# A change to a kernel

A Trainium2 kernel in Tile for eight cores. Each change is traced through the code before it is run; then its result is given, and at the end why.

## The inputs

From the reference program:

~~~python
kernel_name = 'mk_conv_seq_d1_conv_nchw128_3ff15c'
_drawn_inputs = setup_float32
def setup_float32(seed: int = 0):
    np.random.seed(seed)
    _w = jnp.asarray
    def _rec_inputs():
        import jax
        import jax.numpy as jnp
        _gk = jax.random.key(0)
        x = -9.26e-05 + 0.9999 * jax.random.normal(jax.random.fold_in(_gk, 1), (8, 128, 192, 192), jnp.float32)
        return x
    x = _rec_inputs()
    def _L0_conv_setup():
        import jax, jax.numpy as jnp
        import numpy as np
        DN = ('NCHW', 'OIHW', 'NCHW')
        def fake_quant(x, bits):
            qmax = float(2 ** (bits - 1) - 1)
            scale = jnp.maximum(jnp.max(jnp.abs(x)) / qmax, 1e-08)
            q = jnp.clip(jnp.round(x / scale), -qmax - 1.0, qmax) * scale
            return x + jax.lax.stop_gradient(q - x)
        def qconv(x, w, b, groups, pad):
            xq = fake_quant(x, 8)
            wq = fake_quant(w, 4)
            y = jax.lax.conv_general_dilated(xq, wq, window_strides=(1, 1), padding=[(pad, pad), (pad, pad)], feature_group_count=groups, dimension_numbers=DN)
            return y + b[None, :, None, None]
        key = jax.random.key(0)
        ks = jax.random.split(key, 9)
        B, C, H, W = (8, 128, 192, 192)
        x = jax.random.normal(ks[0], (B, C, H, W), dtype=jnp.float32)
        s3 = 1.0 / np.sqrt(9.0)
        s1 = 1.0 / np.sqrt(float(C))
        w1 = jax.random.uniform(ks[1], (C, 1, 3, 3), jnp.float32, -s3, s3)
        b1 = jax.random.uniform(ks[2], (C,), jnp.float32, -s3, s3)
        p1 = jax.random.uniform(ks[3], (C, C, 1, 1), jnp.float32, -s1, s1)
        pb1 = jax.random.uniform(ks[4], (C,), jnp.float32, -s1, s1)
        w2 = jax.random.uniform(ks[5], (C, 1, 3, 3), jnp.float32, -s3, s3)
        b2 = jax.random.uniform(ks[6], (C,), jnp.float32, -s3, s3)
        p2 = jax.random.uniform(ks[7], (C, C, 1, 1), jnp.float32, -s1, s1)
        pb2 = jax.random.uniform(ks[8], (C,), jnp.float32, -s1, s1)
        return {'x': x, 'w1': w1, 'b1': b1, 'p1': p1, 'pb1': pb1, 'w2': w2, 'b2': b2, 'p2': p2, 'pb2': pb2}
    _L0_conv_all = _L0_conv_setup()
    _L0_conv_in = {k: v for k, v in _L0_conv_all.items() if k in ('w1', 'b1', 'p1', 'pb1', 'w2', 'b2', 'p2', 'pb2', )}
    del _L0_conv_all
    return {
        "x": x,
        "L0_conv_w1": _L0_conv_in["w1"],
        "L0_conv_b1": _L0_conv_in["b1"],
        "L0_conv_p1": _L0_conv_in["p1"],
        "L0_conv_pb1": _L0_conv_in["pb1"],
        "L0_conv_w2": _L0_conv_in["w2"],
        "L0_conv_b2": _L0_conv_in["b2"],
        "L0_conv_p2": _L0_conv_in["p2"],
        "L0_conv_pb2": _L0_conv_in["pb2"],
    }
def setup_float32(seed=0):
    import zlib
    import numpy as np
    out = dict(_drawn_inputs(seed))
    spreads = {}
    factors = {'L0_conv_b1': 3.1, 'L0_conv_pb1': 7.097}
    for name, (base, spread) in spreads.items():
        noise = np.random.default_rng([zlib.crc32(name.encode()), seed]).standard_normal(out[name].shape)
        drawn = base * np.exp(spread * noise) if base else spread * noise
        out[name] = jnp.asarray(drawn.astype(out[name].dtype))
    for name, factor in factors.items():
        out[name] = (out[name] * factor).astype(out[name].dtype)
    return out
def setup_inputs():
    return {k: jnp.asarray(v).astype(jnp.bfloat16) for k, v in setup_float32(0).items()}
~~~

## The kernel

This version passes the check below.

~~~python
from contextlib import ExitStack
from concourse.kernels.custom_comms.operand import get_peer_info
from concourse.libnrt import ArmIdentity
from concourse.masks import make_identity
from concourse import mybir
DT = mybir.dt
ALU = mybir.AluOpType
AF = mybir.ActivationFunctionType
AX = mybir.AxisListType
F16, F32, BF16 = DT.float16, DT.float32, DT.bfloat16
GROUP = [list(range(8))]
OFF = 1536.0
MAGIC = 12582912.0
NS = 6
NW = 18
NWS = 2
UN = 2
PW = 66
WIN = 34 * PW
def input_shard_spec():
    return {"x": (("core_a", "core_b", "hbm"), None, None, None)}
LINKS = ((2, 3, 6, 7), (4, 5), (1,))
MOVE = (7.4, 7.4, 3.7)
STORE = 4.37
AHEAD = 3.2
PARTS = ((0, 1536, 3072, 6144),) + ((0, 6144),) * (NS - 1)
READY = ((0.0, 1.3, 5.8),) + tuple((8.6 + 6.5 * s,) for s in range(1, NS))
def unit_schedule():
    share = [[(b - a) / 6144 for a, b in zip(p, p[1:])] for p in PARTS]
    link = {r: k for k, ranks in enumerate(LINKS) for r in ranks}
    todo = [sorted(((r, s) for r in ranks for s in range(NS)), key=lambda u: u[::-1]) for ranks in LINKS]
    total = [len(q) for q in todo]
    slots = [(0.0, ("w", w)) for w in range(NWS)]
    slots += [(READY[s][-1] - 1.0, ("y", s)) for s in range(NS)]
    waiting = [(rdy, "own", s, p) for s in range(NS) for p, rdy in enumerate(READY[s])]
    legs = {r: [] for r in link}
    plan, slot_of, left, busy, credit = [], {}, {}, 0.0, 0.0
    step = 0.05
    for i in range(6000):
        t = i * step
        for slot in sorted(x for x in slots if x[0] <= t):
            opened = [k for k in range(3) if todo[k]]
            if not opened:
                break
            slots.remove(slot)
            work = [sum(w for r in LINKS[k] for _, _, _, w in legs[r]) * MOVE[k] for k in range(3)]
            lag = [(total[k] - len(todo[k])) / total[k] for k in range(3)]
            if t == 0.0:
                k = 2 if len(todo[2]) == total[2] else 0
            elif todo[0] and (work[0] < 16.0 or opened == [0]):
                k = 0
            else:
                k = min((k for k in opened if k), key=lambda k: lag[k], default=0)
            u = todo[k].pop(0)
            slot_of[u] = slot[1]
            plan.append(("grant", u, None))
            credit = max(t, busy if t else t) + 0.6
            for p, rdy in enumerate(READY[u[1]]):
                legs[u[0]].append([max(credit, rdy + 0.4), u, p, share[u[1]][p]])
        for k, ranks in enumerate(LINKS):
            active = [legs[r][0] for r in ranks if legs[r] and legs[r][0][0] <= t]
            for leg in active:
                leg[3] -= step / MOVE[k] / len(active)
                if leg[3] <= 0.0:
                    legs[leg[1][0]].pop(0)
                    waiting.append((t + 0.2, "rem", leg[1], leg[2]))
        waiting.sort()
        while waiting and waiting[0][0] <= t and busy - t <= AHEAD:
            _, kind, u, p = waiting.pop(0)
            plan.append((kind, u, p))
            s = u if kind == "own" else u[1]
            busy = max(busy, t + 1.1) + STORE * share[s][p]
            left[kind, u] = left.get((kind, u), len(share[s])) - 1
            if not left[kind, u]:
                slots.append((busy + 0.6, slot_of[u] if kind == "rem" else ("x", u)))
    assert len(slot_of) == sum(total) and not waiting
    return plan, slot_of
def kernel(tc, ins, outs):
    nc = tc.nc
    V, S, G, PE = nc.vector, nc.scalar, nc.gpsimd, nc.tensor
    x, out = ins["x"], outs[0]
    with ExitStack() as es:
        xp = es.enter_context(tc.sbuf_pool(name="xp", bufs=1))
        yp = es.enter_context(tc.sbuf_pool(name="yp", bufs=1))
        wpool = es.enter_context(tc.sbuf_pool(name="wp", bufs=1))
        tp = es.enter_context(tc.sbuf_pool(name="tp", bufs=2))
        cp = es.enter_context(tc.sbuf_pool(name="cp", bufs=1))
        pp = es.enter_context(tc.psum_pool(name="pp", bufs=1))
        xb = xp.tile([128, NS * 6144], BF16, name="x")
        xg = xb[:].rearrange("p (r c) -> p r c", c=192)
        Y = [yp.tile([128, 3, 2048], F16, name=f"y{s}") for s in range(NS)]
        wins = [wpool.tile([128, 34, PW], F16, name=f"win{i}") for i in range(2)]
        wsl = [wpool.tile([128, 6144], BF16, name=f"wsl{i}") for i in range(NWS)]
        PA = [pp.tile([128, 3, 512], F32, name=f"pa{i}") for i in range(2)]
        PB = [pp.tile([128, 512], F32, name=f"pb{i}") for i in range(2)]
        def bank(b, g):
            return PA[b][:, g, :] if g < 3 else PB[b][:]
        got = [cp.tile([128, 8, 1], F32, name=f"got{i}") for i in range(4)]
        plan, slot_of = unit_schedule()
        units = sorted(slot_of, key=lambda u: (u[1], u[0]))
        cc = es.enter_context(
            tc.collective(
                replica_groups=GROUP,
                shared_outs=[g[:] for g in got] + [xb[:]] + [t[:] for t in Y] + [t[:] for t in wsl],
                sems=4 + NS + sum(len(PARTS[u[1]]) - 1 for u in units),
            )
        )
        credit = cc.sems[4 : 4 + NS]
        legs = [(u, p) for u in units for p in range(len(PARTS[u[1]]) - 1)]
        arrival = {leg: cc.sems[4 + NS + i] for i, leg in enumerate(legs)}
        ENG = mybir.EngineType
        vsched = lambda: tc.manual_schedule(engines={ENG.DVE, ENG.PE})
        wn = cp.tile([128, 2, 9], BF16, name="wn")
        pn = cp.tile([128, 2, 128], BF16, name="pn")
        bn = cp.tile([128, 4], BF16, name="bn")
        for i, nm in enumerate(("L0_conv_w1", "L0_conv_w2")):
            S.dma_start(out=wn[:, i, :], in_=ins[nm][:, :, :, :].rearrange("c o h w -> c (o h w)"))
        for i, nm in enumerate(("L0_conv_p1", "L0_conv_p2")):
            S.dma_start(out=pn[:, i, :], in_=ins[nm][:, :, :, :].rearrange("c i h w -> c (i h w)"))
        for i, nm in enumerate(("L0_conv_b1", "L0_conv_pb1", "L0_conv_b2", "L0_conv_pb2")):
            G.dma_start(out=bn[:, i : i + 1], in_=ins[nm][:].rearrange("(c o) -> c o", o=1))
        xflat = x[0, :, :, :].rearrange("c h w -> c (h w)")
        widths = [1024, 2048] + [3072] * 9 + [1536] * 3 + [1024, 512]
        pieces = [(sum(widths[:n]), w) for n, w in enumerate(widths)]
        for o, w in pieces:
            nc.sync.dma_start(out=xb[:, o : o + w], in_=xflat[:, o : o + w])
        ctr = [0]
        def sc(w=1, dt=F32):
            ctr[0] += 1
            return cp.tile([128, w], dt, name=f"sc{ctr[0]}")
        def ident_op(out, in_, scale=1.0, bias=0.0):
            S.activation(out, in_, AF.Identity, scale=scale, bias=bias)
        acc = cp.tile([128, 2048], F16, name="acc")
        ident = cp.tile([128, 128], F16, name="ident")
        make_identity(nc, ident[:])
        identb = cp.tile([128, 128], BF16, name="identb")
        G.tensor_copy(identb[:], ident[:])
        i32 = cp.tile([128, 32], F16, name="i32")
        G.tensor_tensor(i32[:], ident[:, 0:32], ident[:, 32:64], ALU.add)
        G.tensor_tensor(i32[:], i32[:], ident[:, 64:96], ALU.add)
        G.tensor_tensor(i32[:], i32[:], ident[:, 96:128], ALU.add)
        ones = cp.tile([1, 128], F32, name="ones")
        G.memset(ones[:], 1.0)
        onesb = cp.tile([8, 128], BF16, name="onesb")
        G.memset(onesb[:], 1.0)
        sel = cp.tile([128, 4, 4, 32], BF16, name="sel")
        for t in range(4):
            G.tensor_copy(sel[:, :, t, :], ident[:].rearrange("p (g c) -> p g c", g=4))
        rowT = cp.tile([128, NS, 194], F16, name="rowT")
        rowB = cp.tile([128, NS, 194], F16, name="rowB")
        Ds = cp.tile([128, 9, 32], F16, name="Ds")
        G.memset(Ds[:], 0.0)
        G.memset(wins[1][:], OFF)
        G.memset(rowT[:], OFF)
        G.memset(rowB[:], OFF)
        mx = cp.tile([128, 8], BF16, name="mx")
        mxa = cp.tile([128, 8], F32, name="mxa")
        m8, m8r = cp.tile([8, 1], F32, name="m8"), cp.tile([8, 128], BF16, name="m8r")
        sw, rsw, bsc, bsk = sc(4), sc(4), sc(4), sc(4)
        wf = cp.tile([128, 2, 9], F32, name="wf")
        wq = cp.tile([128, 2, 9], F32, name="wq")
        pf = cp.tile([128, 2, 128], F32, name="pf")
        pq = cp.tile([128, 2, 128], F16, name="pq")
        bw = cp.tile([128, 4], BF16, name="bw")
        D = [cp.tile([128, 9, 32], F16, name=f"D{i}") for i in range(2)]
        Wp = [cp.tile([128, 4, 128], F16, name=f"Wp{i}") for i in range(2)]
        Wps = cp.tile([128, 4, 128], F16, name="Wps")
        bL = cp.tile([128, 4, 4], F32, name="bL")
        nW = [sc(4) for _ in range(2)]
        nP = sc(2)
        wsum, psm = sc(2), sc(2)
        prep = cp.tile([128, 4, 4, 32], F16, name="prep")
        def weights_a():
            for i in range(2):
                V.tensor_reduce(mx[:, 2 * i : 2 * i + 1], wn[:, i, :], AX.X, ALU.max, apply_absolute_value=True)
                V.tensor_reduce(mx[:, 2 * i + 1 : 2 * i + 2], pn[:, i, :], AX.X, ALU.max, apply_absolute_value=True)
            V.tensor_reduce(mx[:, 4:8], bn[:].rearrange("p (a b) -> p a b", b=1), AX.X, ALU.max, apply_absolute_value=True)
            PE.matmul(PB[0][0:8, 0:128], mx[:], identb[:], start=True, stop=True)
        def weights_b():
            V.tensor_reduce(m8[:], PB[0][0:8, 0:128], AX.X, ALU.max)
            V.tensor_scalar(m8r[:], onesb[:], m8[:, 0:1], None, ALU.mult)
            PE.matmul(PB[1][:, 0:8], m8r[:], identb[0:8, 0:8], start=True, stop=True)
        def weights_c():
            V.tensor_copy(mxa[:], PB[1][:, 0:8])
            V.tensor_scalar(sw[:], mxa[:, 0:4], 1.0 / 7.0, 1e-8, ALU.mult, ALU.max)
            V.reciprocal(rsw[:], sw[:])
            V.tensor_tensor(bsc[:], mxa[:, 4:8], rsw[:], ALU.mult)
            V.tensor_scalar(bsk[:], bsc[:], 2.0 / 57000.0, None, ALU.mult)
            V.tensor_scalar(bsk[:, 1:2], bsc[:, 1:2], 2.0 / 60000.0, None, ALU.mult)
            for i in range(2):
                G.tensor_scalar(wf[:, i, :], wn[:, i, :], rsw[:, 2 * i : 2 * i + 1], MAGIC, ALU.mult, ALU.add)
                G.tensor_scalar(wq[:, i, :], wf[:, i, :], MAGIC, None, ALU.subtract)
                G.tensor_scalar(pf[:, i, :], pn[:, i, :], rsw[:, 2 * i + 1 : 2 * i + 2], MAGIC, ALU.mult, ALU.add)
                G.tensor_scalar(pq[:, i, :], pf[:, i, :], MAGIC, None, ALU.subtract)
                G.tensor_tensor(
                    D[i][:],
                    wq[:, i, :].rearrange("p (a o) -> p a o", o=1).to_broadcast([128, 9, 32]),
                    i32[:].rearrange("p (o c) -> p o c", o=1).to_broadcast([128, 9, 32]),
                    ALU.mult,
                )
                G.tensor_copy(bw[:, 2 * i : 2 * i + 1], bn[:, 2 * i : 2 * i + 1])
                for t in range(4):
                    G.tensor_copy(prep[:, :, t, :], pq[:, i, :].rearrange("p (g c) -> p g c", g=4))
                for g in range(4):
                    PE.matmul(
                        PA[0][:, i, 128 * g : 128 * g + 128],
                        prep[:, g, :, :].rearrange("p t c -> p (t c)"),
                        ident[:],
                        start=True,
                        stop=True,
                    )
        def weights_d():
            for i in range(2):
                V.tensor_reduce(wsum[:, i : i + 1], wq[:, i, :], AX.X, ALU.add)
                V.tensor_reduce(psm[:, i : i + 1], pq[:, i, :], AX.X, ALU.add)
                G.tensor_copy(bw[:, 2 * i + 1 : 2 * i + 2], wsum[:, i : i + 1])
            for g in range(4):
                PE.matmul(
                    PA[1][:, 0, 4 * g : 4 * g + 4],
                    sel[:, g, :, :].rearrange("p t c -> p (t c)"),
                    bw[:],
                    start=True,
                    stop=True,
                )
        def warm(n, src, to=PA[0][:, 0, :]):
            w = identb if src.dtype == BF16 else ident
            for _ in range(n):
                PE.matmul(to, w[:], src[:, 0:512], start=True, stop=True)
        accb = wsl[0][:, 0:3072]
        absx = {}
        def vmax2(a, b):
            V.tensor_tensor(a, a, b, ALU.max)
        def absolute(n):
            o, w = pieces[n]
            src = xb[:, o : o + w]
            if n < 2:
                t = accb[:, o : o + w]
            else:
                t = Y[o // 6144][:].rearrange("p a b -> p (a b)")[:, o % 6144 : o % 6144 + w].bitcast(BF16)
            if n in (4, 5, 7, 8, 10, 12, 13):
                S.activation(t, src, AF.Abs)
            else:
                V.tensor_scalar(t.bitcast(DT.uint16), src.bitcast(DT.uint16), 0x7FFF, None, ALU.bitwise_and)
            absx[n] = t
        def halve(n):
            vmax2(absx[n][:, 0:1536], absx[n][:, 1536:3072])
        def gather(n):
            w = min(pieces[n][1], 1536)
            vmax2(accb[:, 0:w], absx[n][:, 0:w])
            if n > 8:
                warm((10, 8, 6, 4, 4, 3, 2)[n - 9], absx[n], PA[1][:, 2, :])
        with vsched():
            for _ in range(45):
                PE.matmul(PA[1][:, 2, 0:128], ident[:], ident[:], start=True, stop=True)
            for n in (4, 5, 7, 8, 10, 12, 13):
                absolute(n)
            absolute(0)
            absolute(1)
            absolute(2)
            vmax2(accb[:, 0:1536], accb[:, 1536:3072])
            halve(2)
            absolute(3)
            gather(2)
            halve(3)
            weights_a()
            gather(3)
            halve(4)
            weights_b()
            absolute(6)
            gather(4)
            halve(5)
            halve(6)
            weights_c()
            gather(5)
            gather(6)
            halve(7)
            absolute(9)
            gather(7)
            halve(8)
            halve(9)
            gather(8)
            absolute(11)
            gather(9)
            weights_d()
            halve(10)
            gather(11)
            gather(10)
            absolute(14)
            gather(12)
            absolute(15)
            gather(13)
            gather(14)
            vmax2(accb[:, 0:512], accb[:, 512:1024])
            vmax2(accb[:, 1024:1536], absx[15])
            vmax2(accb[:, 0:512], accb[:, 1024:1536])
        for i in range(2):
            ident_op(Wp[i][:].rearrange("p g c -> p (g c)"), PA[0][:, i, :])
        ident_op(bL[:].rearrange("p g c -> p (g c)"), PA[1][:, 0, 0:16])
        for i in range(2):
            ident_op(nW[i][:], bL[:, :, 2 * i + 1], scale=-OFF)
        ident_op(nP[:], psm[:], scale=-OFF)
        def allmax(i, src, width):
            loc, one, res = cp.tile([128, 1], src.dtype, name=f"loc{i}"), cp.tile([128, 1], F32, name=f"one{i}"), sc()
            idn = ident if src.dtype == F16 else identb
            while width > 256:
                width //= 2
                V.tensor_tensor(src[:, 0:width], src[:, 0:width], src[:, width : 2 * width], ALU.max)
            V.tensor_reduce(loc[:], src[:, 0:width], AX.X, ALU.max)
            PE.matmul(PB[0][:, 0:128], loc[:].to_broadcast([128, 128]), idn[:], start=True, stop=True)
            V.tensor_reduce(one[:], PB[0][:, 0:128], AX.X, ALU.max)
            warm(10 if i % 2 else 0, src)
            cc.remote_dma_broadcast_einops(got[i][:], one[:], remote_sem=cc.sems[i], repeat="R p f -> S p R f")
            cc.wait_inc(cc.sems[i], 16, acquire=[got[i][:]])
            V.tensor_reduce(res[:], got[i][:].rearrange("p r f -> p (r f)"), AX.X, ALU.max)
            return res
        def unscale(p, s_in, col):
            u, un = sc(), sc()
            G.tensor_scalar(u[:], p[:], s_in[:, 0:1], sw[:, col : col + 1], ALU.mult, ALU.mult)
            G.tensor_scalar(un[:], u[:], 1.0 / 127.0, None, ALU.mult)
            return u, un
        def next_scale(i, u, un, width):
            sn, rn, q = sc(), sc(), sc()
            M = allmax(i, acc[:], width)
            V.tensor_scalar(sn[:], M[:], un[:, 0:1], 1e-8, ALU.mult, ALU.max)
            V.reciprocal(rn[:], sn[:])
            V.tensor_tensor(q[:], rn[:], u[:], ALU.mult)
            return sn, rn, q
        wp512 = Wp[1][:].rearrange("p g c -> p (g c)")
        def dw_scales(i, r_in):
            t, k, ra, bb = sc(), sc(), sc(), sc(4)
            def steps(vop, waiton, fill, ds_free):
                b = vop(V.tensor_scalar(t[:], bsk[:, 2 * i : 2 * i + 1], r_in[:, 0:1], 16002.0 / 57000.0, ALU.mult, ALU.add))
                fill(0)
                waiton(b)
                tb, kb = t[:].bitcast(DT.uint32), k[:].bitcast(DT.uint32)
                b = vop(V.tensor_scalar(tb, tb, 0x7F800000, None, ALU.bitwise_and))
                fill(1)
                waiton(b)
                b = vop(V.tensor_scalar(kb, tb, -1.0, float(0x7F000000), ALU.mult, ALU.add))
                fill(2)
                waiton(b)
                ds_free()
                vop(V.tensor_scalar(Ds[:].rearrange("p a b -> p (a b)"), D[i][:].rearrange("p a b -> p (a b)"), k[:, 0:1], None, ALU.mult))
                fill(3)
                a = vop(V.tensor_tensor(ra[:], r_in[:], rsw[:, 2 * i : 2 * i + 1], ALU.mult))
                waiton(a)
                a = vop(V.scalar_tensor_tensor(bb[:], bL[:, :, 2 * i], ra[:, 0:1], nW[i][:], ALU.mult, ALU.add))
                waiton(a)
                return vop(V.tensor_scalar(bb[:], bb[:], k[:, 0:1], None, ALU.mult))
            return t, k, bb, [t, k, ra, bb, r_in, rsw, bsk, bL, nW[i], D[i], Ds], steps
        def quant(eng, out, in_, q):
            return eng.tensor_scalar(out, in_, q[:, 0:1], OFF, ALU.mult, ALU.add)
        def dw_stage(i, scales, fill_0, fill_v, fill_g, ins_used, rows):
            _, k, bias, chain, steps = scales
            sems = {e: tc.alloc_semaphore(f"dw{i}_{e}") for e in ("pe", "act", "dve", "fv", "fg")}
            masks = [tp.tile([128, 2048], F16, name="scr") for _ in range(2)]
            vcount = [0]
            def vop(inst):
                inst.then_inc(sems["dve"], 1)
                vcount[0] += 1
                return vcount[0]
            def waiton(v):
                V.wait_ge(sems["dve"], v)
            def taps(b, lo, hi):
                for t in range(lo, hi):
                    for g in range(4):
                        for c in range(4):
                            mm = PE.matmul(
                                bank(b, g)[32 * c : 32 * c + 32, :],
                                Ds[32 * g : 32 * g + 32, t, :],
                                wins[b][32 * g : 32 * g + 32, 8 * c + t // 3 : 8 * c + t // 3 + 8, t % 3 : t % 3 + 64],
                                start=(t == 0),
                                stop=(t == 8),
                                tile_position=(32 * g, 32 * c),
                                skip_group_check=True,
                            )
                            if c == 3 and t == 8:
                                mm.then_inc(sems["pe"], 1)
            done = {}
            with tc.tile_critical(done=done):
                for g in range(4):
                    PE.matmul(bank(1, g), ident[:], wp512, start=True, stop=True)
                with nc.Fori(0, NW // 2, engines=[ENG.PE], head_slot={ENG.PE: 164}) as it:
                    taps(1, 6, 9)
                    for b in range(2):
                        PE.wait_ge(sems["fg"], it * 2 + b + 1)
                        PE.wait_ge(sems["fv"], it * 2 + b + 1)
                        PE.wait_ge(sems["act"], it * 8 + 4 * b + 4)
                        taps(b, 0, 6 if b else 9)
                taps(1, 6, 9)
                PE.wait_ge(sems["act"], 4 * (NW - 1) + 8)
                warm(20, wp512)
                last = [0]
                S.sem_inc(sems["act"], 8)
                ready = steps(vop, waiton, lambda part: fill_0(part, vop, waiton, sems), lambda: V.wait_ge(sems["pe"], 4))
                V.wait_ge(sems["pe"], 4)
                fill_v(1, vop, waiton).then_inc(sems["fv"], 1)
                S.wait_ge(sems["dve"], ready)
                for n in range(NW):
                    s, j, b = n // 3, n % 3, n % 2
                    for g in range(4):
                        S.wait_ge(sems["pe"], 4 * n + g + 5)
                        if g == 0 and n + 1 < NW:
                            S.wait_ge(sems["fv"], n + 2)
                            S.wait_ge(sems["fg"], n + 2)
                        S.activation(
                            Y[s][:, j, 512 * g : 512 * g + 512], bank(b, g), AF.Identity, bias=bias[:, g : g + 1]
                        ).then_inc(sems["act"], 1)
                fill_0(4, vop, waiton, sems)
                for n in range(1, NW):
                    G.wait_ge(sems["pe"], 4 * n)
                    fill_g(n).then_inc(sems["fg"], 1)
                tmax = {}
                tmask = {}
                def vmax(n):
                    V.wait_ge(sems["dve"], tmask[n])
                    m = masks[n % 2][:]
                    if n == 0:
                        tmax[n] = vop(V.tensor_copy(acc[:], m))
                    else:
                        V.wait_ge(sems["dve"], tmax[n - 1])
                        tmax[n] = vop(V.tensor_tensor(acc[:], acc[:], m, ALU.max))
                def absmask(out, in_):
                    return vop(
                        V.tensor_scalar(out.bitcast(DT.uint16), in_.bitcast(DT.uint16), 0x7FFF, None, ALU.bitwise_and)
                    )
                def fold(lo, hi, other):
                    last[0] = vop(V.tensor_tensor(acc[:, lo:hi], acc[:, lo:hi], other, ALU.max))
                NF = NW - 4
                for n in range(NF):
                    s, j = n // 3, n % 3
                    V.wait_ge(sems["pe"], 4 * (n + 2))
                    fill_v(n + 2, vop, waiton).then_inc(sems["fv"], 1)
                    if n:
                        vmax(n - 1)
                    V.wait_ge(sems["act"], 4 * (n + 1) + 8)
                    tmask[n] = absmask(masks[n % 2][:], Y[s][:, j, :])
                for n in range(NF, NW):
                    m, y = masks[n % 2], Y[n // 3][:, n % 3, :]
                    if n + 2 < NW:
                        V.wait_ge(sems["pe"], 4 * (n + 2))
                        fill_v(n + 2, vop, waiton).then_inc(sems["fv"], 1)
                    if n == NF:
                        vmax(NF - 1)
                        waiton(tmax[NF - 1])
                        fold(0, 1024, acc[:, 1024:2048])
                    if n < NW - 1:
                        if n == NW - 2:
                            V.wait_ge(sems["act"], 4 * n + 2 + 8)
                            absmask(m[:, 0:1024], y[:, 0:1024])
                            V.wait_ge(sems["act"], 4 * n + 4 + 8)
                            tm = absmask(m[:, 1024:2048], y[:, 1024:2048])
                        else:
                            V.wait_ge(sems["act"], 4 * (n + 1) + 8)
                            tm = absmask(m[:], y)
                        waiton(tm)
                        tm = vop(V.tensor_tensor(m[:, 0:1024], m[:, 0:1024], m[:, 1024:2048], ALU.max))
                        waiton(max(tm, last[0]))
                        fold(0, 1024, m[:, 0:1024])
                        continue
                    V.wait_ge(sems["act"], 4 * n + 2 + 8)
                    tm = absmask(m[:, 0:1024], y[:, 0:1024])
                    waiton(max(tm, last[0]))
                    fold(0, 512, acc[:, 512:1024])
                    tm = vop(V.tensor_tensor(m[:, 0:512], m[:, 0:512], m[:, 512:1024], ALU.max))
                    waiton(max(tm, last[0]))
                    fold(0, 512, m[:, 0:512])
                    V.wait_ge(sems["act"], 4 * n + 4 + 8)
                    tm = absmask(m[:, 1024:2048], y[:, 1024:2048])
                    waiton(max(tm, last[0]))
                    tm = vop(V.tensor_tensor(m[:, 1024:1536], m[:, 1024:1536], m[:, 1536:2048], ALU.max))
                    waiton(tm)
                    fold(0, 512, m[:, 1024:1536])
                done[sems["pe"], 4 * NW + 4] = [*wins, *PA, *PB, Ds, Wp[1], ident]
                done[sems["act"], 4 * NW + 8] = [*Y, *PA, *PB, bias]
                done[sems["dve"], vcount[0]] = [*Y, acc, *masks, *rows, *chain]
                done[sems["fv"], NW] = [*wins, *ins_used]
                done[sems["fg"], NW] = [*wins, *ins_used]
        def colrange(j):
            return max(0, 64 * j - 1), min(192, 64 * j + 65)
        def fill_x(eng, n, lo, hi):
            s, j, b = n // 3, n % 3, n % 2
            c0, c1 = colrange(j)
            r0, r1 = max(32 * s - 1 + lo, 0), min(32 * s - 1 + hi, 192)
            a, e = c0 - (64 * j - 1), c1 - (64 * j - 1)
            return quant(eng, wins[b][:, r0 - 32 * s + 1 : r1 - 32 * s + 1, a:e], xg[:, r0:r1, c0:c1], rx)
        def pads(eng, n):
            s, j, b = n // 3, n % 3, n % 2
            lo, hi = int(s == 0), 34 - int(s == NS - 1)
            if j == 0:
                eng.memset(wins[b][:, lo:hi, 0:1], OFF)
            if j == 2:
                eng.memset(wins[b][:, lo:hi, PW - 1 : PW], OFF)
            if s == 0:
                eng.memset(wins[b][:, 0, :], OFF)
            if s == NS - 1:
                eng.memset(wins[b][:, 33, :], OFF)
        SPLIT = 24
        pads(G, 0)
        sx, rx = sc(), sc()
        with vsched():
            Mx = allmax(0, accb, 512)
            V.tensor_scalar(sx[:], Mx[:], 1.0 / 127.0, 1e-8, ALU.mult, ALU.max)
            V.reciprocal(rx[:], sx[:])
        def fill_x0(part, vop, waiton, sems):
            if part == 4:
                fill_x(G, 0, 19, 34).then_inc(sems["fg"], 1)
                return
            f = fill_x(V, 0, (0, 5, 10, 15)[part], (5, 10, 15, 19)[part])
            if part == 3:
                f.then_inc(sems["fv"], 1)
            else:
                vop(f)
        def fill_xg(n):
            pads(G, n)
            return fill_x(G, n, 0, SPLIT)
        scales1 = dw_scales(0, rx)
        dw_stage(0, scales1, fill_x0, lambda n, vop, waiton: fill_x(V, n, SPLIT, 34), fill_xg, [xb, rx], [xb])
        u1, un1 = unscale(scales1[0], sx, 0)
        def pw_mm(s, j, dst, W, ts=range(4)):
            for g in range(4):
                for i, t in enumerate(ts):
                    PE.matmul(
                        dst[i],
                        W[32 * t : 32 * t + 32, g, :],
                        Y[s][32 * t : 32 * t + 32, j, 512 * g : 512 * g + 512],
                        start=(g == 0),
                        stop=(g == 3),
                        tile_position=(32 * t, 0),
                        skip_group_check=True,
                    )
        with vsched():
            s1, r1, q1 = next_scale(1, u1, un1, 512)
            p2, k2, ra2, bias2 = sc(), sc(), sc(), sc()
            def quant_part(i):
                y = Y[0][:, 0, 512 * i : 512 * i + 512]
                quant(V, y, y, q1)
            V.tensor_scalar(p2[:], bsk[:, 1:2], r1[:, 0:1], 227584.0 / 60000.0, ALU.mult, ALU.add)
            quant_part(0)
            pb = p2[:].bitcast(DT.uint32)
            V.tensor_scalar(pb, pb, 0x7F800000, None, ALU.bitwise_and)
            V.tensor_tensor(ra2[:], r1[:], rsw[:, 1:2], ALU.mult)
            quant_part(1)
            V.tensor_scalar(k2[:].bitcast(DT.uint32), pb, -1.0, float(0x7F000000), ALU.mult, ALU.add)
            V.scalar_tensor_tensor(bias2[:], bn[:, 1:2], ra2[:, 0:1], nP[:, 0:1], ALU.mult, ALU.add)
            quant_part(2)
            V.tensor_scalar(
                Wps[:].rearrange("p g c -> p (g c)"), Wp[0][:].rearrange("p g c -> p (g c)"), k2[:, 0:1], None, ALU.mult
            )
            quant_part(3)
            V.tensor_scalar(bias2[:], bias2[:], k2[:, 0:1], None, ALU.mult)
            u2, un2 = unscale(p2, s1, 1)
            quant(V, Y[0][:, 1, :], Y[0][:, 1, :], q1)
            def c_max(n):
                y = Y[n // 3][:, n % 3, :]
                if n == 0:
                    V.tensor_copy(acc[:], y)
                else:
                    V.tensor_tensor(acc[:], acc[:], y, ALU.max)
            for n in range(NW):
                s, j, b = n // 3, n % 3, n % 2
                y = Y[s][:, j, :]
                if n > 1 and n not in (5, 11):
                    quant(G, y, y, q1)
                m = n + 3
                if m in (5, 11):
                    quant(V, Y[m // 3][:, m % 3, :], Y[m // 3][:, m % 3, :], q1)
                pw_mm(s, j, [bank(b, t) for t in range(4)], Wps)
                S.activation(y[:, 0:1536], PA[b][:].rearrange("p a b -> p (a b)"), AF.Relu, bias=bias2[:, 0:1])
                if n % 3 < 2 or n > 13:
                    V.tensor_scalar(y[:, 1536:2048], PB[b][:], bias2[:, 0:1], 0.0, ALU.add, ALU.max)
                else:
                    S.activation(y[:, 1536:2048], PB[b][:], AF.Relu, bias=bias2[:, 0:1])
                if n:
                    c_max(n - 1)
            warm(24, wp512)
            last = Y[NS - 1][:, 2, :]
            for w in (1024, 512):
                V.tensor_tensor(acc[:, 0:w], acc[:, 0:w], acc[:, w : 2 * w], ALU.max)
            V.tensor_tensor(acc[:, 0:512], acc[:, 0:512], last[:, 1536:2048], ALU.max)
            V.tensor_tensor(acc[:, 512:1024], last[:, 0:512], last[:, 512:1024], ALU.max)
            V.tensor_tensor(acc[:, 0:512], acc[:, 0:512], last[:, 1024:1536], ALU.max)
            V.tensor_tensor(acc[:, 0:512], acc[:, 0:512], acc[:, 512:1024], ALU.max)
        def z(s, j):
            return Y[s][:, j, :].rearrange("p (r c) -> p r c", c=64)
        def fill_zmain(eng, n, lo, hi):
            s, j, b = n // 3, n % 3, n % 2
            return quant(eng, wins[b][:, 1 + lo : 1 + hi, 1:65], z(s, j)[:, lo:hi, :], q2)
        def fill_zrows(eng, n):
            s, j, b = n // 3, n % 3, n % 2
            eng.tensor_copy(wins[b][:, 0, :], rowT[:, s, 64 * j : 64 * j + 66])
            return eng.tensor_copy(wins[b][:, 33, :], rowB[:, s, 64 * j : 64 * j + 66])
        def row_b(s):
            return quant(V, rowB[:, s, 1:193].rearrange("p (j w) -> p j w", j=3), Y[s + 1][:, :, 0:64], q2)
        def row_t(s):
            return quant(V, rowT[:, s, 1:193].rearrange("p (j w) -> p j w", j=3), Y[s - 1][:, :, 1984:2048], q2)
        def fill_zcols(eng, n):
            s, j, b = n // 3, n % 3, n % 2
            if j > 0:
                quant(eng, wins[b][:, 1:33, 0:1], z(s, j - 1)[:, :, 63:64], q2)
            else:
                eng.memset(wins[b][:, 1:33, 0:1], OFF)
            if j < 2:
                quant(eng, wins[b][:, 1:33, 65:66], z(s, j + 1)[:, :, 0:1], q2)
            else:
                eng.memset(wins[b][:, 1:33, 65:66], OFF)
        with vsched():
            s2, r2, q2 = next_scale(2, u2, un2, 512)
        def fill_z0(part, vop, waiton, sems):
            if part == 4:
                fill_zcols(G, 0)
                fill_zmain(G, 0, 20, 32).then_inc(sems["fg"], 1)
                return
            if part == 0:
                rows_at[0] = vop(row_b(0))
            if part == 1:
                waiton(rows_at[0])
                vop(V.tensor_copy(wins[0][:, 0, :], rowT[:, 0, 0:66]))
                vop(V.tensor_copy(wins[0][:, 33, :], rowB[:, 0, 0:66]))
            f = fill_zmain(V, 0, (0, 5, 10, 15)[part], (5, 10, 15, 20)[part])
            if part == 3:
                f.then_inc(sems["fv"], 1)
            else:
                vop(f)
        def fill_zv(n, vop, waiton):
            s = n // 3
            if n == 1:
                rows_at[0] = vop(row_t(1))
            if n % 3 == 0:
                if s + 1 < NS:
                    vop(row_b(s))
                    rows_at[0] = vop(row_t(s + 1))
            vop(fill_zmain(V, n, SPLIT, 32))
            waiton(rows_at[0])
            return fill_zrows(V, n)
        rows_at = [0]
        def fill_zg(n):
            fill_zcols(G, n)
            return fill_zmain(G, n, 0, SPLIT)
        scales3 = dw_scales(1, r2)
        dw_stage(1, scales3, fill_z0, fill_zv, fill_zg, [q2], [rowT, rowB])
        u3, un3 = unscale(scales3[0], s2, 2)
        def add_x(eng, tmp, s, j, lo, hi):
            xa = xg[:, 32 * s + lo : 32 * s + hi, 64 * j : 64 * j + 64]
            eng.tensor_tensor(xa, tmp.rearrange("p (r c) -> p r c", c=64), xa, ALU.add)
        a4, bias4 = sc(), sc()
        with vsched():
            s3, r3, q3 = next_scale(3, u3, un3, 512)
            quant(V, Y[0][:, 0, :], Y[0][:, 0, :], q3)
            V.tensor_tensor(a4[:], s3[:], sw[:, 3:4], ALU.mult)
            quant(V, Y[0][:, 1, :], Y[0][:, 1, :], q3)
            V.scalar_tensor_tensor(bias4[:], nP[:, 1:2], a4[:, 0:1], bn[:, 3:4], ALU.mult, ALU.add)
            quant(V, Y[0][:, 2, :], Y[0][:, 2, :], q3)
            def relu(o, src):
                S.activation(o, src, AF.Relu, bias=bias4[:, 0:1], scale=a4[:, 0:1])
            eighths = [[PA[0][:, 0, :], PA[1][:, 0, :], PB[0][:]], [PB[1][:], PA[0][:, 1, :], PA[1][:, 1, :]]]
            def rows8(js):
                for g in range(4):
                    for j, t in js:
                        PE.matmul(
                            eighths[t][j],
                            Wp[1][32 * t : 32 * t + 32, g, :],
                            Y[0][32 * t : 32 * t + 32, j, 512 * g : 512 * g + 512],
                            start=(g == 0),
                            stop=(g == 3),
                            tile_position=(32 * t, 0),
                            skip_group_check=True,
                        )
            tmp8 = [tp.tile([128, 2048], BF16, name="scr") for _ in range(2)]
            def out8(j, q):
                o = tmp8[q][:, 512 * j : 512 * j + 512]
                relu(o, eighths[q][j])
                add_x(V, o, 0, j, 8 * q, 8 * q + 8)
            rows8([(0, 0)])
            out8(0, 0)
            rows8([(1, 0), (0, 1)])
            out8(1, 0)
            rows8([(2, 0), (1, 1)])
            out8(2, 0)
            out8(0, 1)
            rows8([(2, 1)])
            out8(1, 1)
            out8(2, 1)
            for j in range(3):
                tmp = tp.tile([128, 2048], BF16, name="scr")[:, 0:1024]
                if j == 0:
                    pw_mm(0, j, [PB[0][:], PB[1][:]], Wp[1], ts=range(2, 4))
                    for i in range(2):
                        relu(tmp[:, 512 * i : 512 * i + 512], PB[i][:])
                else:
                    pw_mm(0, j, [PA[j - 1][:, 1, :], PA[j - 1][:, 2, :]], Wp[1], ts=range(2, 4))
                    relu(tmp, PA[j - 1][:, 1:3, :].rearrange("p a b -> p (a b)"))
                add_x(V, tmp, 0, j, 16, 32)
                if j < 2:
                    quant(V, Y[1][:, j, :], Y[1][:, j, :], q3)
            for n in range(3, NW):
                s, j, b = n // 3, n % 3, n % 2
                if n + 2 < NW:
                    y = Y[(n + 2) // 3][:, (n + 2) % 3, :]
                    quant(V, y, y, q3)
                pw_mm(s, j, [bank(b, t) for t in range(4)], Wp[1])
                tmp = tp.tile([128, 2048], BF16, name="scr")
                S.activation(
                    tmp[:, 0:1536], PA[b][:].rearrange("p a b -> p (a b)"), AF.Relu, bias=bias4[:, 0:1], scale=a4[:, 0:1]
                )
                S.activation(tmp[:, 1536:2048], PB[b][:], AF.Relu, bias=bias4[:, 0:1], scale=a4[:, 0:1])
                add_x(V, tmp[:], s, j, 0, 32)
        def slot_ap(slot):
            kind, i = slot
            if kind == "x":
                return xb[:, 6144 * i : 6144 * i + 6144]
            return Y[i][:].rearrange("p a b -> p (a b)").bitcast(BF16) if kind == "y" else wsl[i][:]
        by_logical = {a.logical: a for a in (ArmIdentity(k, n=128) for k in range(128))}
        oflat = out[:, :, :, :].rearrange("b c h w -> b c (h w)")
        for arm in tc.SwitchCoreId([ENG.Pool, ENG.SP], n=128):
            rank = arm.logical % 8
            base = arm.logical - rank
            if rank == 0:
                ms = tc.manual_schedule(engines={ENG.SP, ENG.Pool})
                ms.__enter__()
                stores = []
                for kind, u, p in plan:
                    if kind == "grant":
                        info = get_peer_info(arm.pa, by_logical[base + u[0]].pa)
                        cc.remote_sem_update(
                            credit[u[1]],
                            pid=info.peer_pid,
                            routing_id=info.peer_routing_id,
                            dma_engine_mask=info.peer_dma_mask & -info.peer_dma_mask,
                            release=[slot_ap(slot_of[u])],
                        )
                        continue
                    r, s = (0, u) if kind == "own" else u
                    lo, hi = PARTS[s][p], PARTS[s][p + 1]
                    if kind == "own":
                        src = xb[:, 6144 * s + lo : 6144 * s + hi]
                    else:
                        src = slot_ap(slot_of[u])[:, lo:hi]
                        info = get_peer_info(by_logical[base + r].pa, arm.pa)
                        cc.wait_inc(arrival[u, p], info.peer_dma_mask.bit_count(), acquire=[src])
                    st = nc.sync.dma_start(out=oflat[r, :, 6144 * s + lo : 6144 * s + hi], in_=src)
                    queued, m = 0.0, len(stores)
                    while m and queued < AHEAD:
                        m -= 1
                        queued += stores[m][1]
                    m -= 1
                    if m >= 0 and queued >= AHEAD:
                        tc.add_manual_dep(
                            st.ins,
                            stores[m][0].ins.name,
                            mybir.DependencyInfo(mybir.DependencyClass.Sync, mybir.DependencyReason.DATA),
                            reason="few stores queued ahead of the credits",
                        )
                    stores.append((st, STORE * (hi - lo) / 6144))
                ms.__exit__(None, None, None)
            else:
                info = get_peer_info(arm.pa, by_logical[base].pa)
                for s in range(NS):
                    cc.wait_inc(credit[s], 1, block_collective=True)
                    for p, (lo, hi) in enumerate(zip(PARTS[s], PARTS[s][1:])):
                        cc.remote_dma(
                            slot_ap(slot_of[rank, s])[:, lo:hi],
                            xb[:, 6144 * s + lo : 6144 * s + hi],
                            remote_sem=arrival[(rank, s), p],
                            pid=info.peer_pid,
                            routing_id=info.peer_routing_id,
                            dma_engine_mask=info.peer_dma_mask,
                        )
~~~

## The check

Each version is built for the chip and then run in the instruction-level simulator with its race detector on. The run must end, and the outputs must be finite and agree with the reference within bounds. A version can fail by a data race, a semaphore race, a deadlock, NaN or inf, wrong values, a read of memory that it has not written, or a refusal by the build. The simulator fills memory that was never written with NaN and refuses most reads of bytes that still belong to an earlier tile. Tile gives a tile its slot at its first write; tiles of one tag take their slots in the order in which the code first writes them, while other ready work may be reordered; a deadlock over slots is found when the kernel is built. The race detector takes semaphore waits and drains, with what follows from them, as order. Queue order serves between TensorE's matmuls and transposes, except in the row-tile case below; on another engine it does not order a compute instruction's write after an earlier compute instruction's read, whatever the distance. It also counts as data races, when nothing orders them, two engines on one PSUM bank and 32-partition quadrant, reads included; two matmuls from different row tiles of one tiling mode into one bank and quadrant; and two Pool instructions in which different Q7 cores both read or both write the same 16 partitions, the cores being counted from each operand's start partition. A wait on an engine's compute instruction covers its earlier compute instructions. Most reads of SBUF or PSUM bytes last written under another tensor's name are refused, padding included.

## Change 1, to the kernel above

~~~diff
--- before.py
+++ after.py
@@ -154,7 +154,7 @@
         G.memset(rowT[:], OFF)
         G.memset(rowB[:], OFF)
         mx = cp.tile([128, 8], BF16, name="mx")
-        mxa = cp.tile([128, 8], F32, name="mxa")
+        mxa, mxb = cp.tile([128, 4], F32, name="mxa"), cp.tile([128, 4], BF16, name="mxb")
         m8, m8r = cp.tile([8, 1], F32, name="m8"), cp.tile([8, 128], BF16, name="m8r")
         sw, rsw, bsc, bsk = sc(4), sc(4), sc(4), sc(4)
         wf = cp.tile([128, 2, 9], F32, name="wf")
@@ -170,23 +170,35 @@
         nP = sc(2)
         wsum, psm = sc(2), sc(2)
         prep = cp.tile([128, 4, 4, 32], F16, name="prep")
-        def weights_a():
+        def small_a():
             for i in range(2):
                 V.tensor_reduce(mx[:, 2 * i : 2 * i + 1], wn[:, i, :], AX.X, ALU.max, apply_absolute_value=True)
                 V.tensor_reduce(mx[:, 2 * i + 1 : 2 * i + 2], pn[:, i, :], AX.X, ALU.max, apply_absolute_value=True)
-            V.tensor_reduce(mx[:, 4:8], bn[:].rearrange("p (a b) -> p a b", b=1), AX.X, ALU.max, apply_absolute_value=True)
-            PE.matmul(PB[0][0:8, 0:128], mx[:], identb[:], start=True, stop=True)
-        def weights_b():
-            V.tensor_reduce(m8[:], PB[0][0:8, 0:128], AX.X, ALU.max)
-            V.tensor_scalar(m8r[:], onesb[:], m8[:, 0:1], None, ALU.mult)
-            PE.matmul(PB[1][:, 0:8], m8r[:], identb[0:8, 0:8], start=True, stop=True)
-        def weights_c():
-            V.tensor_copy(mxa[:], PB[1][:, 0:8])
+            PE.matmul(PB[0][0:4, 0:128], mx[:, 0:4], identb[:], start=True, stop=True)
+            V.tensor_reduce(m8[0:4, :], PB[0][0:4, 0:128], AX.X, ALU.max)
+            V.tensor_scalar(m8r[0:4, :], onesb[0:4, :], m8[0:4, 0:1], None, ALU.mult)
+            PE.matmul(PB[1][:, 0:4], m8r[0:4, :], identb[0:4, 0:4], start=True, stop=True)
+        def small_b():
+            V.tensor_copy(mxa[:, 0:4], PB[1][:, 0:4])
+        def small_c():
             V.tensor_scalar(sw[:], mxa[:, 0:4], 1.0 / 7.0, 1e-8, ALU.mult, ALU.max)
+        def small_d():
             V.reciprocal(rsw[:], sw[:])
-            V.tensor_tensor(bsc[:], mxa[:, 4:8], rsw[:], ALU.mult)
+            weights_c()
+        def bias_a():
+            V.tensor_reduce(mxb[:], bn[:].rearrange("p (a b) -> p a b", b=1), AX.X, ALU.max, apply_absolute_value=True)
+            PE.matmul(PB[0][0:4, 0:128], mxb[:], identb[:], start=True, stop=True)
+        def bias_b():
+            V.tensor_reduce(m8[0:4, :], PB[0][0:4, 0:128], AX.X, ALU.max)
+        def bias_c():
+            V.tensor_scalar(m8r[0:4, :], onesb[0:4, :], m8[0:4, 0:1], None, ALU.mult)
+            PE.matmul(PB[1][:, 0:4], m8r[0:4, :], identb[0:4, 0:4], start=True, stop=True)
+        def bias_d():
+            V.tensor_tensor(bsc[:], PB[1][:, 0:4], rsw[:], ALU.mult)
+        def bias_e():
             V.tensor_scalar(bsk[:], bsc[:], 2.0 / 57000.0, None, ALU.mult)
             V.tensor_scalar(bsk[:, 1:2], bsc[:, 1:2], 2.0 / 60000.0, None, ALU.mult)
+        def weights_c():
             for i in range(2):
                 G.tensor_scalar(wf[:, i, :], wn[:, i, :], rsw[:, 2 * i : 2 * i + 1], MAGIC, ALU.mult, ALU.add)
                 G.tensor_scalar(wq[:, i, :], wf[:, i, :], MAGIC, None, ALU.subtract)
@@ -237,56 +249,64 @@
                 t = accb[:, o : o + w]
             else:
                 t = Y[o // 6144][:].rearrange("p a b -> p (a b)")[:, o % 6144 : o % 6144 + w].bitcast(BF16)
-            if n in (4, 5, 7, 8, 10, 12, 13):
+            if n in ON_ACT:
                 S.activation(t, src, AF.Abs)
             else:
                 V.tensor_scalar(t.bitcast(DT.uint16), src.bitcast(DT.uint16), 0x7FFF, None, ALU.bitwise_and)
             absx[n] = t
-        def halve(n):
-            vmax2(absx[n][:, 0:1536], absx[n][:, 1536:3072])
+        def halve(n, eng=V):
+            eng.tensor_tensor(absx[n][:, 0:1536], absx[n][:, 0:1536], absx[n][:, 1536:3072], ALU.max)
         def gather(n):
             w = min(pieces[n][1], 1536)
             vmax2(accb[:, 0:w], absx[n][:, 0:w])
             if n > 8:
                 warm((10, 8, 6, 4, 4, 3, 2)[n - 9], absx[n], PA[1][:, 2, :])
+        ON_ACT = (4, 5, 7, 10, 12, 13)
         with vsched():
             for _ in range(45):
                 PE.matmul(PA[1][:, 2, 0:128], ident[:], ident[:], start=True, stop=True)
-            for n in (4, 5, 7, 8, 10, 12, 13):
+            for n in ON_ACT:
                 absolute(n)
             absolute(0)
             absolute(1)
+            small_a()
             absolute(2)
+            small_b()
             vmax2(accb[:, 0:1536], accb[:, 1536:3072])
+            small_c()
             halve(2)
+            small_d()
             absolute(3)
             gather(2)
             halve(3)
-            weights_a()
+            bias_a()
             gather(3)
+            bias_b()
             halve(4)
-            weights_b()
+            bias_c()
+            halve(5, G)
+            gather(4)
+            bias_d()
             absolute(6)
-            gather(4)
-            halve(5)
+            bias_e()
             halve(6)
-            weights_c()
+            weights_d()
+            gather(6)
+            halve(7, G)
             gather(5)
-            gather(6)
-            halve(7)
+            absolute(8)
+            halve(8)
+            gather(8)
             absolute(9)
+            halve(9)
             gather(7)
-            halve(8)
-            halve(9)
-            gather(8)
+            gather(9)
             absolute(11)
-            gather(9)
-            weights_d()
+            gather(11)
             halve(10)
-            gather(11)
             gather(10)
+            gather(12)
             absolute(14)
-            gather(12)
             absolute(15)
             gather(13)
             gather(14)
~~~

### Trace

1. The diff, hunk by hunk.
 - Hunk 1: `mxa` becomes [128,4] F32, and a new `mxb` [128,4] BF16 is added in pool `cp`.
 - Hunk 2: `weights_a/b/c` are split into `small_a..d` (weight maxima, columns 0:4) and `bias_a..e` (bias maxima). These touch `mx`, `mxb`, `m8`, `m8r`, PB[0], PB[1], `sw`, `rsw`, `bsc`, `bsk`. `weights_c` keeps the Pool quantisation and the PE matmuls into PA[0].
 - Hunk 3: piece 8 leaves ACT through `ON_ACT`. `halve` gains an engine, and `halve(5, G)` and `halve(7, G)` run on Pool. The order of absolutes, halves, gathers and `weights_d` changes.

2. Python names. Does any function use a name not yet bound? `small_d` calls `weights_c`, defined lower, but the call happens inside `vsched`. `ON_ACT` is bound before the first `absolute(n)`. `halve(n, eng=V)` takes V from the kernel's first lines. All resolve.

3. Space. Per-partition bytes:
 - The large pools: `xb` 73728, Y 6×12288 = 73728, windows 2×4512 = 9024 (4488 padded to 32), wsl 24576, scr 2×4096 = 8192. Sum 189248.
 - `cp`: tiles up to `onesb` 6176, `sel` 1024, rows 4672, `Ds` 576, `mx`+`mxa`+`m8`+`m8r` 352, `wf`+`wq`+`pf`+`pq` 1728, `bw` 32, D 1152, Wp and Wps 3072, `bL` 64, `prep` 1024, 44 `sc` tiles 1408, loc and one tiles 256. Sum 21536, and `mxb` adds 32.
 - The total is 210816 against about 212992 (the Trainium skill's SBUF page gives roughly 208 KiB usable). It fits with about 2 KiB left.

4. Small chain, shapes. `PE.matmul(PB[0][0:4, 0:128], mx[:, 0:4], identb[:])` has K=128, M=4, N=128, so row j holds column j of `mx`. The loop writes columns 0, 1, 2 and 3 for i=0,1. Columns 4:8 are never written now; does anything read them? The only reader takes `mx[:, 0:4]`. `m8[0:4]` is written and then read as a scalar by partitions 0..3. `m8r[0:4]` has K=4 against `identb[0:4, 0:4]`, giving [128,4] in PB[1] with column j equal to maximum j. `mxa[:, 0:4]` covers its whole tile. `sw` has the same columns w1, p1, w2, p2 as before.

5. Bias chain. `mxb` takes four values from `bn` in order b1, pb1, b2, pb2, the order old columns 4:8 had. `bias_d` reads `PB[1][:, 0:4]` and `rsw`. Is a PSUM input legal there? The PSUM page allows VectorE one PSUM tensor input; the second is in SBUF and both are F32 over [128,4]. `rsw` is written in `small_d`, earlier on DVE. `bsk` is written whole, then column 1 is overwritten, as intended.

6. Reuse of shared buffers. `m8`, `m8r`, PB[0] and PB[1] are used twice.
 - PB[0]: `bias_a` writes after the `small_a` reduction that read it.
 - `m8r`: `bias_c` rewrites it after the small matmul read it.
 - PB[1]: the `bias_c` matmul follows the `small_b` copy in emitted order. Had `small_b` come later, the bias maxima would replace the weight maxima. The sequence is `small_a`, `absolute(2)`, `small_b`, and `bias_c` comes only after `halve(4)`.
 Each pair is a tracked tile access, so semaphores order the engines, and bank sharing between PE and DVE is serialised.

7. Could the fixed DVE and PE orders form a cycle with Pool? PE holds the `weights_c` matmuls before `bias_a`'s. Those wait for `prep`, which Pool makes from `rsw`, written in `small_d` on DVE before `bias_b`. For i=1, Pool waits for the i=0 matmuls to read `prep`, and PE has those ahead. DVE's wait in `bias_b` ends when PE passes them. In `weights_d` Pool copies `wsum` into `bw`; DVE's reductions need only `wq` and `pq`, Pool work already emitted. `halve(5, G)` and `halve(7, G)` need only ACT's absolutes 5 and 7. ACT needs only the input pieces for those. `gather(5)` and `gather(7)` wait on Pool, and no Pool work that they need depends on a later DVE instruction. No loop exists, wherever Tile slots the two halves on Pool.

8. Pool halves, legality and races. Piece 5 starts at 12288, which is Y[2] bytes viewed as BF16 elements 0..3071; piece 7 starts at 18432, Y[3] elements 0..3071. Output and first input coincide exactly and all operands start at partition 0, so each Q7 core stays on its own 16 partitions. No PSUM operand occurs. The Trainium skill's GPSIMD page lists elementwise max as slower there, not as forbidden. The second input 1536:3072 is disjoint from the output. Who touches these bytes next? `gather(5)` and `gather(7)` on DVE, through tracked dependencies; the depthwise stage overwrites Y only after the scale, itself dependent on those gathers. Port contention with DVE costs time and does not change values.

9. Coverage of the maximum.
 - Absolutes: ACT does 4, 5, 7, 10, 12, 13; DVE does 0, 1, 2, 3, 6, 8, 9, 11, 14, 15. All 16.
 - Halves: 2, 3, 4, 5, 6, 7, 8, 9, 10, which are all the 3072-wide pieces.
 - Gathers: 2, 3, 4, 6, 5, 8, 7, 9, 11, 10, 12, 13, 14; piece 15 enters through `vmax2(accb[:, 1024:1536], absx[15])`.
 - Is any gather ahead of its halve? 5 comes after `halve(5, G)`, 8 after `halve(8)`, 7 after `halve(7, G)`, 9 after `halve(9)` and 10 after `halve(10)`. None is.
 - `accb` folds pieces 0 and 1 before `gather(2)`.
 The maximum is order-free, so `Mx` is unchanged.

10. PSUM around the moved `weights_d`. It writes PA[1] bank 0 (16 columns), while warm matmuls write PA[1] bank 2 and `weights_c` writes PA[0] banks 0 and 1. ACT's later `ident_op` reads of PA[0] and PA[1] bank 0 depend on these writers. The warm tuple is indexed by n-9, from 9 to 14, all inside seven entries. `bw` columns 0 and 2 come from `weights_c`, columns 1 and 3 from `weights_d`; all are written before the `sel` matmuls.

11. Forecast. No fault is certain or shown possible. The riskiest new access is Pool's in-place `halve(5, G)` and `halve(7, G)` on Y bytes that DVE gathers, closed by the tracked write-to-read dependency in `vmax2(accb[:, 0:w], absx[n][:, 0:w])`. Next is the PB[1] reuse, closed by the `small_b` copy preceding `bias_c`. A pass is expected.

Verdict before the run: it passes the check (chance of passing: 89 in 100).

### Result

The version was refused by the build.

~~~text
AssertionError: tensor_tensor on nc.gpsimd: max with in0 dt.bfloat16, in1 dt.bfloat16 and out dt.bfloat16 has no Pool-engine datapath: with a floating-point out the Pool engine runs only pow, or add, subtract and mult on floating-point inputs (neuron-cc: NCC_IBIR766 "the Pool engine only supports pow/add/subtract/mult for float TensorTensor", or NCC_IXCG966 / NCC_IXCG083 when in0 is a 32- or 64-bit integer); use nc.vector.tensor_tensor
~~~

## Trying a fix

The build refuses an elementwise `max` on Pool whose two inputs and output are all bfloat16. The change gives `halve` an `eng` argument, and `halve(5, G)` is the first call to reach `eng.tensor_tensor(..., ALU.max)` with Pool. Piece 5 was written by `absolute(5)` into the Y[2] view taken by `.bitcast(BF16)`, so all three operands have the dtype named. With a floating-point output, Pool has only pow, add, subtract and mult for this instruction. `halve(7, G)` repeats the slip on Y[3]. The printed `G.tensor_tensor` calls use add and mult, and `add_x` is called with V. A repair can put both maxima on an engine that has them. The default `eng=V` does this at the two calls, which keeps their places and the rest of the change.

~~~diff
--- before.py
+++ after.py
@@ -285,5 +285,5 @@
             halve(4)
             bias_c()
-            halve(5, G)
+            halve(5)
             gather(4)
             bias_d()
@@ -293,5 +293,5 @@
             weights_d()
             gather(6)
-            halve(7, G)
+            halve(7)
             gather(5)
             absolute(8)
~~~

Both halves become the same DVE maximum as the other seven, so no Pool `max` remains. Each still precedes its gather and waits only for ACT's absolute 5 or 7, which needs just an input piece, so the fixed DVE order gains no cycle. No tile or byte is added. The remaining risk is a second fault hidden by the refusal, in the four-row matmuls or the moved `weights_c`; shapes and PB reuse read as sound. A pass is expected. Chance of passing: 90 in 100.

The patched version passed the check.

The pass confirms that moving both maxima to VectorE cures the fault, and that the refusal hid no second one for the check; the patched version was not run on a chip. It adds no extra order beyond DVE's own queue. It gives up one part of the change, the two halves on Pool and their possible overlap with DVE work. The `eng` argument of `halve` is left without a caller that uses it.

## Why change 1 failed

The rule comes from the build's message: whether Pool can run a `tensor_tensor` depends on the operation and the dtypes together, and a floating-point output leaves no maximum there. In the passing kernel every one of these halves went through `vmax2`, which calls `V.tensor_tensor`. The engine written in that helper kept the bfloat16 maxima off Pool.

On a chip. The build refuses this version, so no program exists and nothing reaches a chip.

The trace in hindsight. Step 8 went wrong. It says that the GPSIMD page "lists elementwise max as slower there, not as forbidden". The row of that page's selection table on elementwise add, mul and max is advice about speed, not a list of the operations that Pool supports. Legality was inferred from a missing prohibition, and the dtype was not paired with the operation, though the step itself notes the BF16 view.

The printed code gave a warning: every Pool `tensor_tensor` in the passing kernel is `ALU.add` or `ALU.mult`, as in `G.tensor_tensor(i32[:], ident[:, 0:32], ident[:, 32:64], ALU.add)`, while each `ALU.max` `tensor_tensor` is on V. That made `max` on Pool a new combination to prove.

Step 11 repeats the error: it names the two Pool halves as the riskiest access but weighs only their ordering. Step 9 holds, and its coverage of the maximum stands in the patched version too, since the two halves keep their places and change only their engine.

To carry over. When a change moves a `tensor_tensor` to Pool, check the operation together with the input and output dtypes: by the build's message, `max` with a floating-point output has no Pool datapath. A page's remark that an operation is slower there does not establish that it is legal.
